# A change to a kernel

A Trainium2 kernel in raw Bass. Each change is traced through the code before it is run; then its result is given, and at the end why.

## The kernel

This version passes the check below. Parts that the changes do not touch are left out, as marked.

~~~python
from contextlib import ExitStack
import concourse.bass as bass
from concourse import mybir
P = 128
ALU = mybir.AluOpType
ACT = mybir.ActivationFunctionType
AXX = mybir.AxisListType.X
F32 = mybir.dt.float32
F32R = mybir.dt.float32r
F16 = mybir.dt.float16
I32 = mybir.dt.int32
NB, T, C = 128, 128, 384
GB = 4
NG = NB // GB
KC = C // P
NH, HD = 12, 32
HPC = P // HD
STACK = 3
NE = 3
GH = 32
H1_POOL = 2
VG = C + GH
EPS = 1e-5
H_SCALE = 2.0 ** 6
QK_SHIFT = 2.0 ** -13
EXP_BITS = 0x7F800000
EXP_ONE = 1 << 23
W_TOP = 13
TINY = 2.0 ** -40
A_SCALE = float(C) ** -0.5
B_SCALE = float(P) ** -0.5
MASKED = 1.0e30
A_RING, B_RING = 5, 3
EVAC = {"hT": "dve", "qk": "act", "v": "dve", "score": "dve", "turn": "act", "mix": "dve", "proj": "dve"}
RING = {"A": A_RING, "B": B_RING}
FIRST_STEPS = {}
ORDER_OF_STEPS = {
    "pe": """
        A.score.0.0 A.v.0 A.score.0.1 A.v.1 A.score.0.2 A.v.2 A.v.3 B.hT.0 B.hT.1 A.score.1.0 B.hT.2
# ... lines 40 to 75 left out
def parse(word):
    word, _, group = word.partition("@")
    stage, kind, *at = word.split(".")
    step = (stage, kind, *([int(n) for n in at] + [0, 0])[:2])
    return (step, int(group)) if group else step
def ahead(step):
    return step[0] == "A" and step[1] in ("hT", "qk", "stack")
def whole_program(engine):
    first = [parse(word) for word in FIRST_STEPS.get(engine, "").split()]
    order = [parse(word) for word in ORDER_OF_STEPS[engine].split()]
    program = list(first)
    for turn in range(2 if first else 0, NG + 2):
        for step in order:
            group = turn - (0 if ahead(step) else 1 if step[0] == "A" else 2)
            if 0 <= group < NG:
                program.append((step, group))
    return program
GATE_LINKS = 17
def evac_engine(step):
    return "dve" if step[:2] == ("A", "qk") else EVAC.get(step[1])
def count(group, per_group, k):
    return group * per_group + k
def build(nc, x, adj, wq, wk, wv, wo, a_bv, a_bo, wqk, bqk, wv2, wg1, wp, b_bv, bg1, wg2, bg2, b_bp,
          conv_w, conv_b, out):
    with ExitStack() as ctx:
        def sb(name, shape, dt=F32):
            return ctx.enter_context(nc.sbuf_tensor(name, shape, dt))
        def sem(name):
            return ctx.enter_context(nc.semaphore(name))
        bank = {s: [ctx.enter_context(nc.psum_tensor(f"{s}_bank{k}", [P, 512], F32)) for k in range(RING[s])]
                for s in "AB"}
        def parts(name, n, dt):
            return sb(f"{name}_hi", [P, KC, n], dt), sb(f"{name}_lo", [P, KC, n], dt)
        WQ, WK, WV, WQ2, WK2 = (parts(n, C, F16) for n in ("wq", "wk", "wv", "wq2", "wk2"))
        WO, WP = (parts(n, C, F32R) for n in ("wo", "wp"))
        WV2 = parts("wv2g", VG, F16)
        wmax, wtop, wscale, winv, hinv = (sb(n, [P, 6]) for n in ("wmax", "wtop", "wscale", "winv", "hinv"))
        wexp = sb("wexp", [P, 6], I32)
        s_unit = sb("s_unit", [P, 1])
        adj_unit = sb("adj_unit", [P, 1])
        s_kk = sb("s_kk", [P, 1])
        q2_unit = sb("q2_unit", [P, 1])
        conv_mid = sb("conv_mid", [P, 1])
        ident = sb("ident", [P, P])
# ... lines 120 to 127 left out
        wg2_row = sb("wg2_row", [P, NE, GH])
        bqk_col = sb("bqk_col", [P, 2 * KC])
        bq_neg = sb("bq_neg", [P, KC])
        conv_in = sb("conv_in", [P, 4])
        conv_neg = sb("conv_neg", [P, 4])
        conv_b0 = sb("conv_b0", [P, 1])
        xin = sb("xin", [P, GB, C])
        xres = sb("xres", [P, GB, C])
        h1 = sb("h1", [P, GB, C])
        hT_hi = sb("hT_hi", [P, KC, GB * T], F16)
        hT_lo = sb("hT_lo", [P, KC, GB * T], F16)
        q_parts, k_parts = ([sb(f"{n}_{p}", [P, KC, GB * T], F16) for p in ("hi", "lo")] for n in "qk")
        Qs = sb("Qs", [STACK * HD, NH, GB * T], F16)
        Ks = sb("Ks", [STACK * HD, NH, GB * T], F16)
        V = sb("V", [P, GB, C])
        S = [sb(f"S{k}", [P, NH, T]) for k in range(2)]
        raw_score = [sb(f"raw_score{k}", [P, HPC, T]) for k in range(KC)]
        PT = [sb(f"PT{k}", [P, HPC * T]) for k in range(KC)]
        oT_hi = [sb(f"oT_hi{k}", [P, KC, T], F32R) for k in range(2)]
        oT_lo = [sb(f"oT_lo{k}", [P, KC, T], F32R) for k in range(2)]
        adj2 = sb("adj2", [P, GB, T])
        bn1 = sb("bn1", [P, GB, 6])
        mv1 = sb("mv1", [P, GB, 2])
        ve1 = sb("ve1", [P, GB])
        rstd1 = sb("rstd1", [P, GB])
        nmean1 = sb("nmean1", [P, GB])
        smin = [sb(f"smin{k}", [P, NH]) for k in range(2)]
        smax = [sb(f"smax{k}", [P, NH]) for k in range(2)]
# ... lines 156 to 166 left out
        V2 = sb("V2", [P, GB, VG])
# ... lines 168 to 185 left out
        products = {s: sem(f"{s.lower()}_products") for s in ("A", "ahead", "B")}
        evacuated = {(s, e): sem(f"{s.lower()}_{e}_evacuated") for s in ("A", "ahead", "B") for e in ("act", "dve")
                     if (s, e) != ("ahead", "act")}
        hi_ready = {s: sem(f"{s.lower()}_hi_ready") for s in ("A", "ahead", "B")}
        consts_loaded = sem("consts_loaded")
        raw_loaded = [sem(f"raw_loaded{n}") for n in range(8)]
        consts_built, consts_zeroed = sem("consts_built"), sem("consts_zeroed")
        maxima, tops, scale_step, scales_ready = (sem(n) for n in ("maxima", "tops", "scale_step", "scales_ready"))
        qs_stacked, ks_stacked = sem("qs_stacked"), sem("ks_stacked")
        w_hi, w_lo, bias_scaled = sem("w_hi"), sem("w_lo"), sem("bias_scaled")
        x_loaded, adj_loaded, adj_scaled, stored = sem("x_loaded"), sem("adj_loaded"), sem("adj_scaled"), sem("stored")
        stats1, moments1, vareps1, rstd1_done, h1_ready = (sem(n) for n in (
            "stats1", "moments1", "vareps1", "rstd1_done", "h1_ready"))
        stats2, moments2, vareps2, rstd2_done, h2_ready = (sem(n) for n in (
            "stats2", "moments2", "vareps2", "rstd2_done", "h2_ready"))
        h1_share_ready = sem("h1_share_ready")
# ... lines 202 to 208 left out
        def counted(step):
            return "ahead" if ahead(step) else step[0]
        def ordinals(engine, kept):
            place, n = {}, dict.fromkeys(products, 0)
            for step, g in program[engine]:
                if kept(step):
                    n[counted(step)] += 1
                    place[step, g] = n[counted(step)]
            return place
        product_place = ordinals("pe", lambda step: True)
        evac_place = {e: ordinals(e, lambda step: evac_engine(step) == e) for e in ("act", "dve")}
        hi_place = ordinals("act", lambda step: step[1] in ("hT", "mix") or step[:2] == ("A", "qk"))
        ring = {s: [at for at in program["pe"] if at[0][0] == s] for s in "AB"}
        ring_place = {at: n for s in "AB" for n, at in enumerate(ring[s])}
        def bank_of(step, g):
            return bank[step[0]][ring_place[step, g] % RING[step[0]]]
        def wait_products(eng, step, g):
            eng.wait_ge(products[counted(step)], product_place[step, g])
        def wait_hi(eng, step, g):
            eng.wait_ge(hi_ready[counted(step)], hi_place[step, g])
        def wait_evacuated(eng, step, g):
            e = evac_engine(step)
            eng.wait_ge(evacuated[counted(step), e], evac_place[e][step, g])
        def wait_bank(eng, step, g):
            n = ring_place[step, g] - RING[step[0]]
            if n >= 0:
                wait_evacuated(eng, *ring[step[0]][n])
        def following(g):
            return g + 1
        def before(g):
            return g - 1
        def groups(eng, name, do):
            for step, g in program[name]:
                do(step, g, g == NG - 1)
        def dram_group(t, g):
            return t[g * GB:(g + 1) * GB].rearrange("b t c -> t b c")
        raw = [(wq, WQ, S[0], C, 0), (wk, WK, S[1], C, 1), (wv, WV, q2, C, 2), (wo, WO, k2, C, None),
               (wqk[:, :, 0:C], WQ2, x1, C, 3), (wqk[:, :, C:2 * C], WK2, x1res, C, 4), (wp, WP, h2, C, None),
               (wv2, WV2, V2, VG, 5)]
        def staged(t, n):
            flat = t[:].rearrange("p a b -> p (a b)")
            return flat[:, 0:KC * n].rearrange("p (c n) -> p c n", c=KC)
        rows = [(a_bv, bv_row[:]), (a_bo, bo_row[:]), (b_bv, bvg_row[:, 0:C]), (bg1, bvg_row[:, C:VG]),
                (b_bp, bp_row[:]), (bg2, bg2_row[:])]
        block = ctx.enter_context(nc.Block())
        @block.sync
        def _(sp):
            sp.dma_start(xin[:], dram_group(x, 0)).then_inc(x_loaded, 16)
            sp.dma_start(adj2[:], dram_group(adj, 0)).then_inc(adj_loaded, 16)
            def load_raw(n):
                src, _, stage, width, _ = raw[n]
                if n < 7:
                    sp.dma_start(staged(stage, width), src).then_inc(raw_loaded[n], 16)
                else:
                    sp.dma_start(staged(stage, width)[:, :, 0:C], src).then_inc(raw_loaded[n], 16)
                    sp.dma_start(staged(stage, width)[:, :, C:VG], wg1).then_inc(raw_loaded[n], 16)
            for n in range(3):
                load_raw(n)
            for src, dst in rows:
                sp.dma_start(dst, src.unsqueeze(0).broadcast_to([P, dst.shape[1]])).then_inc(consts_loaded, 16)
            sp.dma_start(wg2_row[:], wg2.unsqueeze(0).broadcast_to([P, NE, GH])).then_inc(consts_loaded, 16)
            sp.dma_start(bqk_col[:], bqk).then_inc(consts_loaded, 16)
            sp.dma_start(conv_in[:, 0:3], conv_w).then_inc(consts_loaded, 16)
            sp.dma_start(conv_in[:, 3:4], conv_b).then_inc(consts_loaded, 16)
            for n in range(3, 8):
                load_raw(n)
            def do(step, g, last):
                stage, kind, b, _ = step
                if (stage, kind) == ("A", "res") and not last:
                    sp.wait_ge(xres_ready, count(g, 1, 1))
                    sp.dma_start(xin[:], dram_group(x, following(g))).then_inc(x_loaded, 16)
                if (stage, kind) == ("A", "stack"):
                    wait_evacuated(sp, ("A", "qk", (b + 1) * KC - 1, 0), g)
                    if not g == 0:
                        wait_products(sp, ("A", "score", GB - 1, KC - 1), before(g))
                    src, dst, done = ((q_parts, Qs, qs_stacked), (k_parts, Ks, ks_stacked))[b]
                    heads = dst[:].rearrange("p (c j) t -> p c j t", c=KC)
                    for n in range(STACK):
                        part = src[n // 2 if b == 0 else n % 2]
                        for j in range(HPC):
                            sp.dma_start(heads[n * HD:(n + 1) * HD, :, j, :],
                                         part[j * HD:(j + 1) * HD, :, :]).then_inc(done, 16)
                if (stage, kind) == ("A", "adj") and not last:
                    wait_evacuated(sp, ("A", "score", GB - 1, KC - 1), g)
                    sp.dma_start(adj2[:], dram_group(adj, following(g))).then_inc(adj_loaded, 16)
                if (stage, kind) == ("B", "proj"):
                    wait_evacuated(sp, step, g)
                    sp.dma_start(out[g * GB + b], x1res[:, b, :]).then_inc(stored, 16)
            groups(sp, "sp", do)
            sp.wait_ge(stored, 16 * NB)
        @block.tensor
        def _(pe):
            pe.wait_ge(consts_built, 1)
            def three_pass(dst, left, right, wait_chunk=None):
                pairs = [(0, 0), (0, 1), (1, 0)]
                for c in range(KC):
                    if wait_chunk:
                        wait_chunk(c)
                    for n, (a, b) in enumerate(pairs):
                        mm = nc.tensor.matmul(dst, left(c)[a], right(c)[b], start=(c == 0 and n == 0),
                                              stop=(c == KC - 1 and n == 2))
                return mm
            def tok(b):
                return slice(b * T, (b + 1) * T)
            def do(step, g, last):
                stage, kind, b, c = step
                if kind not in EVAC:
                    return
                A = stage == "A"
                wait_bank(pe, step, g)
                dst = bank_of(step, g)
                wait_hT = (lambda c: wait_evacuated(pe, (stage, "hT", c, 0), g)) if b == 0 else None
# ... lines 321 to 331 left out
                elif kind == "qk":
                    if g == 0 and b % KC == 0:
                        pe.wait_ge(w_lo, (1 if A else 5) + b // KC)
                    W = ((WQ, WK) if A else (WQ2, WK2))[b // KC]
# ... lines 336 to 381 left out
                elif kind == "proj":
# ... lines 383 to 385 left out
                    L = (oT_hi[b % 2], oT_lo[b % 2]) if A else (yT_hi[b % 2], yT_lo[b % 2])
                    W = WO if A else WP
# ... lines 388 to 391 left out
        def _(act):
            def split_hi(n):
                _, (hi, _), stage, width, col = raw[n]
                act.wait_ge(raw_loaded[n], 32 if n == 7 else 16)
                if col is None:
                    ins = nc.scalar.activation(hi[:], staged(stage, width), ACT.Copy)
                else:
                    act.wait_ge(scales_ready, 1 + col // 3)
                    ins = nc.scalar.activation(hi[:], staged(stage, width), ACT.Copy, scale=wscale[:, col:col + 1])
                ins.then_inc(w_hi, 1)
            act.wait_ge(consts_built, 1)
            nc.scalar.activation(act_warm[:], ident[:, 0:1], ACT.Exp)
            for n in range(2):
                split_hi(n)
            def do(step, g, last):
                stage, kind, b, c = step
                A = stage == "A"
                src = bank_of(step, g) if kind in EVAC else None
                if kind == "hT":
                    wait_products(act, step, g)
                    nc.scalar.activation(hT_hi[:, b, :], src[:, :], ACT.Copy, scale=H_SCALE)\
                        .then_inc(hi_ready[counted(step)], 1)
                    if A and g == 0 and b == KC - 1:
                        split_hi(2)
                elif kind == "qk" and A:
                    wait_products(act, step, g)
                    if not g == 0:
                        act.wait_ge((qs_stacked, ks_stacked)[b // KC], count(g, 16 * STACK * HPC, 0))
                    dst = (q_parts, k_parts)[b // KC][0][:, b % KC, :]
                    nc.scalar.activation(dst, src[:, :], ACT.Copy,
                                         scale=-QK_SHIFT if b < KC else QK_SHIFT).then_inc(hi_ready["ahead"], 1)
                    if g == 0 and b == 2 * KC - 1:
                        for n in range(3, len(raw)):
                            split_hi(n)
                        act.wait_ge(w_lo, len(raw))
                        act.wait_ge(bias_scaled, 4)
                elif kind == "qk":
                    wait_products(act, step, g)
                    if b == 0:
                        nc.scalar.activation(q2raw[:], src[:, :], ACT.Identity, bias=bqk_col[:, 0:1],
# ... lines 432 to 470 left out
        def _(dve):
            def split_lo(n):
                _, (hi, lo), stage, width, col = raw[n]
                dve.wait_ge(w_hi, n + 1)
                if col is None:
                    ins = nc.vector.tensor_tensor(lo[:], staged(stage, width), hi[:].bitcast(F32), ALU.subtract)
                else:
                    ins = nc.vector.scalar_tensor_tensor(out=lo[:], in0=staged(stage, width),
                                                         scalar=wscale[:, col:col + 1], in1=hi[:],
                                                         op0=ALU.mult, op1=ALU.subtract)
                ins.then_inc(w_lo, 1)
            k_scale = [0]
            def link_scale(ins):
                ins.then_inc(scale_step, 1)
                k_scale[0] += 1
                dve.wait_ge(scale_step, k_scale[0])
            def weight_scales(half_of):
                cols = slice(3 * half_of, 3 * half_of + 3)
                for n, (_, _, stage, width, col) in enumerate(raw):
                    if col is not None and col // 3 == half_of:
                        dve.wait_ge(raw_loaded[n], 32 if n == 7 else 16)
                        ins = nc.vector.tensor_reduce(wmax[:, col:col + 1], staged(stage, width), mybir.AxisListType.XY,
                                                      ALU.max, apply_absolute_value=True)
                ins.then_inc(maxima, 1)
                if half_of == 0:
                    dve.wait_ge(rstd1_done, 1)
                    for b in range(H1_POOL, GB):
                        ins = nc.vector.tensor_scalar(h1[:, b, :], xin[:, b, :], mv1[:, b, 0:1], rstd1[:, b:b + 1],
                                                      ALU.subtract, ALU.mult)
                    ins.then_inc(h1_share_ready, 1)
                dve.wait_ge(tops, half_of + 1)
                link_scale(nc.vector.tensor_scalar(wtop[:, cols], wtop[:, cols], TINY, None, ALU.max))
                link_scale(nc.vector.tensor_scalar(wexp[:, cols], wtop[:, cols].bitcast(I32), EXP_BITS, None,
                                                   ALU.bitwise_and))
                link_scale(nc.vector.tensor_scalar(wscale[:, cols].bitcast(I32), wexp[:, cols], -1.0,
                                                   float((254 + W_TOP) * EXP_ONE), ALU.mult, ALU.add))
                link_scale(nc.vector.tensor_scalar(winv[:, cols].bitcast(I32), wscale[:, cols].bitcast(I32), -1.0,
                                                   float(254 * EXP_ONE), ALU.mult, ALU.add))
                link_scale(nc.vector.tensor_scalar(hinv[:, cols], winv[:, cols], 1.0 / H_SCALE, None, ALU.mult))
                if half_of == 0:
                    link_scale(nc.vector.tensor_tensor(s_kk[:], hinv[:, 0:1], hinv[:, 1:2], ALU.mult))
                    link_scale(nc.vector.tensor_scalar(s_unit[:], s_kk[:], A_SCALE / QK_SHIFT ** 2, None, ALU.mult))
                    link_scale(nc.vector.reciprocal(s_kk[:], s_unit[:]))
                    ins = nc.vector.tensor_scalar(adj_unit[:], s_kk[:], -2.0, None, ALU.mult)
                else:
                    ins = nc.vector.tensor_scalar(q2_unit[:], hinv[:, 3:4], -B_SCALE, None, ALU.mult)
                ins.then_inc(scales_ready, 1)
            def layernorm1(g):
                dve.wait_ge(x_loaded, count(g, 16, 16))
                for b in range(GB):
                    ins = nc.vector.bn_stats(bn1[:, b, :], xin[:, b, :])
                ins.then_inc(stats1, 1)
                dve.wait_ge(stats1, count(g, 1, 1))
                for b in range(GB):
                    ins = nc.vector.bn_aggr(mv1[:, b, :], bn1[:, b, :])
                ins.then_inc(moments1, 1)
            layernorm1(0)
            weight_scales(0)
            for n in range(2):
                split_lo(n)
            def other_weights():
                split_lo(3)
                weight_scales(1)
                dve.wait_ge(scales_ready, 2)
                dve.wait_ge(consts_loaded, 16 * (len(rows) + 4))
                nc.vector.tensor_scalar(bq_neg[:], bqk_col[:, 0:KC], -B_SCALE, None, ALU.mult).then_inc(bias_scaled, 1)
                nc.vector.tensor_scalar(conv_neg[:], conv_in[:], -B_SCALE, None, ALU.mult).then_inc(bias_scaled, 1)
                dve.wait_ge(bias_scaled, 2)
                nc.vector.scalar_tensor_tensor(out=conv_b0[:], in0=bqk_col[:, 0:1], scalar=conv_neg[:, 1:2],
                                               in1=conv_neg[:, 3:4], op0=ALU.mult, op1=ALU.add).then_inc(bias_scaled, 1)
                nc.vector.tensor_tensor(conv_mid[:], conv_neg[:, 1:2], hinv[:, 3:4], ALU.mult).then_inc(bias_scaled, 1)
                for n in range(4, len(raw)):
                    split_lo(n)
                dve.wait_ge(w_lo, len(raw))
                dve.wait_ge(consts_built, 1)
            def gate(part, g):
                k = [(0, 6, 11)[part]]
                def link(ins):
                    ins.then_inc(gate_step, 1)
                    k[0] += 1
                    dve.wait_ge(gate_step, count(g, GATE_LINKS, k[0]))
                def over_e(t):
                    return t[:].rearrange("p e b -> p b e")
                def each_e(col):
                    return col[:].unsqueeze(1).broadcast_to([P, NE, GB])
                logit, shifted, e1, gates, e2, lowest, sel = g_tmp
                lmax, esum, einv, gmin, wsum, winv = g_col
                v = nc.vector
                if part == 0:
                    wait_evacuated(dve, ("B", "v", GB - 1, 0), g)
                    link(v.tensor_scalar(g_hid[:], V2[:, :, C:VG], 0.0, None, ALU.max))
                    for e in range(NE):
                        ins = v.tensor_tensor(g_prod[:, e], g_hid[:],
                                              wg2_row[:, e, :].unsqueeze(1).broadcast_to([P, GB, GH]), ALU.mult)
                    link(ins)
                    link(v.tensor_reduce(sel[:], g_prod, AXX, ALU.add))
                    link(v.tensor_tensor(logit[:], sel[:], bg2_row[:].unsqueeze(2).broadcast_to([P, NE, GB]), ALU.add))
                    ins = v.tensor_reduce(lmax[:], over_e(logit), AXX, ALU.max)
                    link(ins)
                    v.tensor_tensor(shifted[:], logit[:], each_e(lmax), ALU.subtract).then_inc(gate_step, 1)
                elif part == 1:
                    dve.wait_ge(gate_exp, count(g, 2, 1))
                    link(v.tensor_reduce(esum[:], over_e(e1), AXX, ALU.add))
                    link(v.reciprocal(einv[:], esum[:]))
                    link(v.tensor_tensor(gates[:], e1[:], each_e(einv), ALU.mult))
                    link(v.tensor_reduce(gmin[:], over_e(gates), AXX, ALU.min))
                    v.tensor_tensor(sel[:], gates[:], each_e(gmin), ALU.not_equal)
                    v.tensor_tensor(lowest[:], gates[:], each_e(gmin), ALU.is_equal).then_inc(gate_step, 1)
                else:
                    dve.wait_ge(gate_step, count(g, GATE_LINKS, 11))
                    link(v.tensor_tensor(sel[:, 0:2, :], sel[:, 0:2, :], lowest[:, 1:3, :], ALU.max))
                    link(v.tensor_tensor(sel[:, 0, :], sel[:, 0, :], lowest[:, 2, :], ALU.max))
                    dve.wait_ge(gate_exp, count(g, 2, 2))
                    link(v.tensor_tensor(gates[:], e2[:], sel[:], ALU.mult))
                    link(v.tensor_reduce(wsum[:], over_e(gates), AXX, ALU.add))
                    link(v.reciprocal(winv[:], wsum[:]))
                    link(v.tensor_tensor(g_w[:], gates[:], each_e(winv), ALU.mult))
            def do(step, g, last):
                stage, kind, b, c = step
                A = stage == "A"
                src = bank_of(step, g) if kind in EVAC else None
                freed = evacuated[counted(step), "dve"]
                if kind == "hT":
                    wait_hi(dve, step, g)
                    nc.vector.scalar_tensor_tensor(out=hT_lo[:, b, :], in0=src[:, :], scalar=H_SCALE,
                                                   in1=hT_hi[:, b, :], op0=ALU.mult, op1=ALU.subtract)\
                        .then_inc(freed, 1)
                elif kind == "qk":
                    wait_hi(dve, step, g)
                    hi, lo = ((q_parts, k_parts)[b // KC][n][:, b % KC, :] for n in range(2))
                    nc.vector.scalar_tensor_tensor(out=lo, in0=src[:, :], scalar=-QK_SHIFT if b < KC else QK_SHIFT,
                                                   in1=hi, op0=ALU.mult, op1=ALU.subtract).then_inc(freed, 1)
                    if g == 0 and b == 0:
                        split_lo(2)
                    if g == 0 and b == 2 * KC - 1:
                        other_weights()
                elif kind == "mix":
                    wait_hi(dve, step, g)
                    hi, lo = (oT_hi[b % 2], oT_lo[b % 2]) if A else (yT_hi[b % 2], yT_lo[b % 2])
# ... lines 610 to 689 left out
        def _(pool):
# ... lines 691 to 699 left out
            def scale_adj(g):
                pool.wait_ge(adj_loaded, count(g, 16, 16))
                nc.gpsimd.tensor_scalar(adj2[:], adj2[:], adj_unit[:], 1.0, ALU.mult, ALU.mult).then_inc(adj_scaled, 1)
            def largest(n):
                pool.wait_ge(maxima, n + 1)
                nc.gpsimd.partition_all_reduce(wtop[:, 3 * n:3 * n + 3], wmax[:, 3 * n:3 * n + 3], P,
                                               bass.bass_isa.ReduceOp.max).then_inc(tops, 1)
            def layernorm1(g):
                pool.wait_ge(moments1, count(g, 1, 1))
                nc.gpsimd.tensor_scalar(nmean1[:], mv1[:, :, 0], -1.0, None, ALU.mult)
                nc.gpsimd.tensor_scalar(ve1[:], mv1[:, :, 1], EPS, None, ALU.add).then_inc(vareps1, 1)
                pool.wait_ge(vareps1, count(g, 1, 1))
                nc.gpsimd.tensor_tensor(rstd1[:], ve1[:], half[:], ALU.pow).then_inc(rstd1_done, 1)
                pool.wait_ge(rstd1_done, count(g, 1, 1))
                for b in range(H1_POOL if g == 0 else GB):
                    if g == 0 and b == 1:
                        largest(0)
                    ins = nc.gpsimd.tensor_scalar(h1[:, b, :], xin[:, b, :], nmean1[:, b:b + 1], rstd1[:, b:b + 1],
                                                  ALU.add, ALU.mult)
                ins.then_inc(h1_ready, 1)
            layernorm1(0)
            pool.wait_ge(scales_ready, 1)
            scale_adj(0)
            largest(1)
            pool.wait_ge(consts_loaded, 16 * (len(rows) + 4))
            pool.wait_ge(w_lo, len(raw))
            def do(step, g, last):
                stage, kind, b, c = step
                A = stage == "A"
                if kind == "res" and A:
                    if not g == 0:
                        wait_evacuated(pool, ("A", "proj", GB - 1, 0), before(g))
                    nc.gpsimd.tensor_tensor(xres[:], xin[:], bo_row[:].unsqueeze(1).broadcast_to([P, GB, C]),
                                            ALU.add).then_inc(xres_ready, 1)
                elif kind == "res":
                    wait_evacuated(pool, ("A", "proj", GB - 1, 0), g)
                    pool.wait_ge(moments2, count(g, GB, GB))
                    if not g == 0:
                        pool.wait_ge(stored, count(g, 16 * GB, 0))
                    nc.gpsimd.tensor_tensor(x1res[:], x1[:], bp_row[:].unsqueeze(1).broadcast_to([P, GB, C]),
                                            ALU.add).then_inc(x1res_ready, 1)
                elif kind == "norm" and A:
                    pool.wait_ge(row_factor, count(g, GB, b + 1))
                    for n in range(KC):
                        hs = slice(n * HPC, (n + 1) * HPC)
                        nc.gpsimd.tensor_tensor(S[b % 2][:, hs, :], S[b % 2][:, hs, :],
                                                rowf[b % 2][:, hs].unsqueeze(2).broadcast_to([P, HPC, T]),
                                                ALU.mult).then_inc(normed, 1)
                elif kind == "norm":
                    pool.wait_ge(row_factor2, count(g, GB, b + 1))
                    nc.gpsimd.tensor_tensor(S2[b % 2][:], S2[b % 2][:],
                                            row2f[b % 2][:].unsqueeze(2).broadcast_to([P, NE, T]),
                                            ALU.mult).then_inc(normed2, 1)
                elif kind == "ln2":
                    pool.wait_ge(moments2, count(g, GB, b + 1))
                    nc.gpsimd.tensor_scalar(nmean2[:, b:b + 1], mv2[:, b, 0:1], -1.0, None, ALU.mult)
                    nc.gpsimd.tensor_scalar(ve2[:, b:b + 1], mv2[:, b, 1:2], EPS, None, ALU.add).then_inc(vareps2, 1)
                    pool.wait_ge(vareps2, count(g, GB, b + 1))
                    nc.gpsimd.tensor_tensor(rstd2[:, b:b + 1], ve2[:, b:b + 1], half[:, 0:1],
                                            ALU.pow).then_inc(rstd2_done, 1)
                    pool.wait_ge(rstd2_done, count(g, GB, b + 1))
                    nc.gpsimd.tensor_scalar(h2[:, b, :], x1[:, b, :], nmean2[:, b:b + 1], rstd2[:, b:b + 1],
                                            ALU.add, ALU.mult).then_inc(h2_ready, 1)
                elif kind == "ln1" and not last:
                    wait_products(pool, ("A", "hT", KC - 1, 0), g)
                    layernorm1(following(g))
                elif kind == "adj" and not last:
                    scale_adj(following(g))
            groups(pool, "pool", do)
def kernel(**inputs):
# ... lines 770 to 772 left out
    def rows(w):
        w = np.asarray(w)
        return np.ascontiguousarray(w.reshape(w.shape[0] // P, P, w.shape[1]).transpose(1, 0, 2))
    def flat(name):
        return np.ascontiguousarray(np.asarray(inputs[name]).reshape(-1))
    a, f = "L0_gnn_", "L0_ffn_"
    wv2 = np.asarray(inputs[f + "Wv"]).transpose(1, 0, 2).reshape(C, C)
# ... lines 780 to 802 left out
    aps = {n: nc.dram_tensor(f"in_{n}", v.shape, F32, kind="ExternalInput").ap() for n, v in arrays.items()}
    out = nc.dram_tensor("out", (NB, T, C), F32, kind="ExternalOutput").ap()
# ... lines 805 to 808 left out
~~~

## The check

Each version is built for the chip and then run in the instruction-level simulator with its race detector on. The run must end, and the outputs must be finite and agree with the reference within bounds. A version can fail by a data race, a semaphore race, a deadlock, NaN or inf, wrong values, a read of memory that it has not written, or a refusal by the build. The simulator fills memory that was never written with NaN and refuses most reads of bytes that still belong to an earlier tile.

## Change 1, to the kernel above

~~~diff
--- before.py
+++ after.py
@@ -33,7 +33,45 @@
 A_RING, B_RING = 5, 3
 EVAC = {"hT": "dve", "qk": "act", "v": "dve", "score": "dve", "turn": "act", "mix": "dve", "proj": "dve"}
 RING = {"A": A_RING, "B": B_RING}
-FIRST_STEPS = {}
+FIRST_STEPS = {
+    "pe": """
+        W.turn.0@0 W.spread.0@0
+        A.hT.0@0 A.hT.1@0 A.hT.2@0 A.qk.0@0 A.qk.1@0 A.qk.2@0 A.qk.3@0 A.qk.4@0 W.turn.1@0 A.qk.5@0
+        W.spread.1@0 A.hT.0@1 A.hT.1@1 A.hT.2@1 A.v.0@0 A.v.1@0 A.v.2@0 A.v.3@0 A.qk.0@1
+        A.score.0.0@0 A.score.0.1@0 A.score.0.2@0 A.qk.1@1 A.score.1.0@0 A.qk.2@1
+        A.score.1.1@0 A.score.1.2@0 A.qk.3@1 A.turn.0.0@0 A.turn.0.1@0 A.turn.0.2@0 A.score.2.0@0 A.mix.0@0
+        A.score.2.1@0 A.score.2.2@0 A.qk.4@1 A.proj.0@0 A.turn.1.0@0 A.turn.1.1@0 A.turn.1.2@0
+        A.score.3.0@0 A.mix.1@0 A.score.3.1@0 A.score.3.2@0 A.qk.5@1 A.proj.1@0 A.turn.2.0@0
+        A.turn.2.1@0 A.turn.2.2@0 A.mix.2@0 A.proj.2@0 A.turn.3.0@0 A.turn.3.1@0 A.turn.3.2@0 A.mix.3@0 A.proj.3@0
+    """,
+    "act": """
+        W.hi.0@0 A.hT.0@0 A.hT.1@0 A.hT.2@0 W.hi.1@0 A.qk.0@0 A.qk.1@0 A.qk.2@0 A.qk.3@0 A.qk.4@0
+        W.hi.2@0 A.qk.5@0 A.hT.0@1 A.hT.1@1 A.hT.2@1 W.stack.1@0 W.hi.3@0 A.qk.0@1 A.score.0.0@0 A.score.0.1@0
+        A.qk.1@1 A.score.0.2@0 A.score.1.0@0 A.qk.2@1 A.score.1.1@0 A.score.1.2@0 A.qk.3@1
+        A.turn.0.0@0 A.turn.0.1@0 A.turn.0.2@0 A.score.2.0@0 A.mix.0@0 A.score.2.1@0 A.score.2.2@0 A.qk.4@1
+        A.turn.1.0@0 A.turn.1.1@0 A.turn.1.2@0 A.score.3.0@0 A.mix.1@0 A.score.3.1@0 A.score.3.2@0 A.qk.5@1
+        W.hi.4@0 A.turn.2.0@0 A.turn.2.1@0 A.turn.2.2@0 A.mix.2@0 W.hi.5@0 A.turn.3.0@0 A.turn.3.1@0
+        A.turn.3.2@0 A.mix.3@0 W.hi.6@0 W.hi.7@0
+    """,
+    "dve": """
+        W.max.0@0 W.max.1@0 W.share.0@0 W.scale.0@0 W.unit.0@0
+        W.lo.0@0 A.hT.0@0 A.hT.1@0 A.hT.2@0 W.lo.1@0 A.qk.0@0 W.max.2@0 A.qk.1@0 W.max.4@0 A.qk.2@0 W.max.5@0
+        A.qk.3@0 W.max.7@0 A.qk.4@0 W.scale.1@0 W.lo.2@0 A.qk.5@0 W.unit.1@0 A.ln1@0 W.bias.0@0 A.hT.0@1 A.hT.1@1
+        A.hT.2@1 A.v.0@0 A.v.1@0 W.lo.3@0 A.v.2@0 A.v.3@0 A.qk.0@1
+        A.score.0.0@0 A.score.0.1@0 A.smax.0.0@0 A.score.0.2@0 A.smax.0.1@0 A.qk.1@1 A.score.1.0@0 A.smax.0.2@0
+        A.norm.0@0 A.smax.1.0@0 A.qk.2@1 A.score.1.1@0 A.smax.1.1@0 A.score.1.2@0 A.smax.1.2@0 A.qk.3@1
+        A.norm.1@0 A.score.2.0@0 A.smax.2.0@0 A.mix.0@0 A.score.2.1@0 A.smax.2.1@0 A.score.2.2@0 A.smax.2.2@0
+        A.qk.4@1 A.proj.0@0 A.norm.2@0 A.score.3.0@0 A.smax.3.0@0 A.mix.1@0 A.score.3.1@0 A.smax.3.1@0
+        A.score.3.2@0 A.smax.3.2@0 A.qk.5@1 W.lo.4@0 A.proj.1@0 A.norm.3@0 A.ln2.0@0 A.ln2.1@0 A.mix.2@0 W.lo.5@0
+        A.proj.2@0 A.ln2.2@0 A.mix.3@0 W.lo.6@0 A.proj.3@0 A.ln2.3@0 W.lo.7@0
+    """,
+    "pool": """
+        A.res@0 A.ln1@0 A.norm.0@0 A.norm.1@0 A.norm.2@0 A.ln2.0@0 A.norm.3@0 A.adj@0 A.ln2.1@0 A.ln2.2@0 A.ln2.3@0
+    """,
+    "sp": """
+        A.res@0 A.stack.0@0 A.stack.1@0 A.adj@0 A.stack.0@1 A.stack.1@1
+    """,
+}
 ORDER_OF_STEPS = {
     "pe": """
         A.score.0.0 A.v.0 A.score.0.1 A.v.1 A.score.0.2 A.v.2 A.v.3 B.hT.0 B.hT.1 A.score.1.0 B.hT.2
@@ -111,6 +149,7 @@
         WV2 = parts("wv2g", VG, F16)
         wmax, wtop, wscale, winv, hinv = (sb(n, [P, 6]) for n in ("wmax", "wtop", "wscale", "winv", "hinv"))
         wexp = sb("wexp", [P, 6], I32)
+        top_col = sb("top_col", [4, 2])
         s_unit = sb("s_unit", [P, 1])
         adj_unit = sb("adj_unit", [P, 1])
         s_kk = sb("s_kk", [P, 1])
@@ -190,7 +229,8 @@
         consts_loaded = sem("consts_loaded")
         raw_loaded = [sem(f"raw_loaded{n}") for n in range(8)]
         consts_built, consts_zeroed = sem("consts_built"), sem("consts_zeroed")
-        maxima, tops, scale_step, scales_ready = (sem(n) for n in ("maxima", "tops", "scale_step", "scales_ready"))
+        maxima, maxima_turned, tops, tops_spread = (sem(n) for n in ("maxima", "maxima_turned", "tops", "tops_spread"))
+        scale_step, wscale_ready, scales_ready = (sem(n) for n in ("scale_step", "wscale_ready", "scales_ready"))
         qs_stacked, ks_stacked = sem("qs_stacked"), sem("ks_stacked")
         w_hi, w_lo, bias_scaled = sem("w_hi"), sem("w_lo"), sem("bias_scaled")
         x_loaded, adj_loaded, adj_scaled, stored = sem("x_loaded"), sem("adj_loaded"), sem("adj_scaled"), sem("stored")
@@ -215,7 +255,7 @@
                     n[counted(step)] += 1
                     place[step, g] = n[counted(step)]
             return place
-        product_place = ordinals("pe", lambda step: True)
+        product_place = ordinals("pe", lambda step: step[0] != "W")
         evac_place = {e: ordinals(e, lambda step: evac_engine(step) == e) for e in ("act", "dve")}
         hi_place = ordinals("act", lambda step: step[1] in ("hT", "mix") or step[:2] == ("A", "qk"))
         ring = {s: [at for at in program["pe"] if at[0][0] == s] for s in "AB"}
@@ -245,6 +285,7 @@
         raw = [(wq, WQ, S[0], C, 0), (wk, WK, S[1], C, 1), (wv, WV, q2, C, 2), (wo, WO, k2, C, None),
                (wqk[:, :, 0:C], WQ2, x1, C, 3), (wqk[:, :, C:2 * C], WK2, x1res, C, 4), (wp, WP, h2, C, None),
                (wv2, WV2, V2, VG, 5)]
+        scale_part = (slice(0, 2), slice(2, 6))
         def staged(t, n):
             flat = t[:].rearrange("p a b -> p (a b)")
             return flat[:, 0:KC * n].rearrange("p (c n) -> p c n", c=KC)
@@ -254,28 +295,23 @@
         @block.sync
         def _(sp):
             sp.dma_start(xin[:], dram_group(x, 0)).then_inc(x_loaded, 16)
-            sp.dma_start(adj2[:], dram_group(adj, 0)).then_inc(adj_loaded, 16)
             def load_raw(n):
                 src, _, stage, width, _ = raw[n]
-                if n < 7:
-                    sp.dma_start(staged(stage, width), src).then_inc(raw_loaded[n], 16)
-                else:
-                    sp.dma_start(staged(stage, width)[:, :, 0:C], src).then_inc(raw_loaded[n], 16)
-                    sp.dma_start(staged(stage, width)[:, :, C:VG], wg1).then_inc(raw_loaded[n], 16)
+                sp.dma_start(staged(stage, width), src).then_inc(raw_loaded[n], 16)
             for n in range(3):
                 load_raw(n)
-            for src, dst in rows:
+            for src, dst in rows[:2]:
                 sp.dma_start(dst, src.unsqueeze(0).broadcast_to([P, dst.shape[1]])).then_inc(consts_loaded, 16)
-            sp.dma_start(wg2_row[:], wg2.unsqueeze(0).broadcast_to([P, NE, GH])).then_inc(consts_loaded, 16)
-            sp.dma_start(bqk_col[:], bqk).then_inc(consts_loaded, 16)
-            sp.dma_start(conv_in[:, 0:3], conv_w).then_inc(consts_loaded, 16)
-            sp.dma_start(conv_in[:, 3:4], conv_b).then_inc(consts_loaded, 16)
-            for n in range(3, 8):
-                load_raw(n)
+            load_raw(3)
+            load_raw(6)
+            for src, dst in rows[2:5]:
+                sp.dma_start(dst, src.unsqueeze(0).broadcast_to([P, dst.shape[1]])).then_inc(consts_loaded, 16)
             def do(step, g, last):
                 stage, kind, b, _ = step
                 if (stage, kind) == ("A", "res") and not last:
                     sp.wait_ge(xres_ready, count(g, 1, 1))
+                    if g == 0:
+                        sp.wait_ge(h1_share_ready, 1)
                     sp.dma_start(xin[:], dram_group(x, following(g))).then_inc(x_loaded, 16)
                 if (stage, kind) == ("A", "stack"):
                     wait_evacuated(sp, ("A", "qk", (b + 1) * KC - 1, 0), g)
@@ -285,7 +321,7 @@
                     heads = dst[:].rearrange("p (c j) t -> p c j t", c=KC)
                     for n in range(STACK):
                         part = src[n // 2 if b == 0 else n % 2]
-                        for j in range(HPC):
+                        for j in range(HPC // 2 if g == 0 and b == 1 else HPC):
                             sp.dma_start(heads[n * HD:(n + 1) * HD, :, j, :],
                                          part[j * HD:(j + 1) * HD, :, :]).then_inc(done, 16)
                 if (stage, kind) == ("A", "adj") and not last:
@@ -312,6 +348,17 @@
                 return slice(b * T, (b + 1) * T)
             def do(step, g, last):
                 stage, kind, b, c = step
+                if stage == "W":
+                    n = scale_part[b].stop - scale_part[b].start
+                    if kind == "turn":
+                        pe.wait_ge(maxima, (2, 6)[b])
+                        nc.tensor.transpose(bank["B"][0][0:n, 0:P], wmax[:, scale_part[b]],
+                                            ident[:]).then_inc(maxima_turned, 1)
+                    else:
+                        pe.wait_ge(tops, b + 1)
+                        nc.tensor.matmul(bank["B"][1][:, 0:n], top_col[0:n, b:b + 1].broadcast_to([n, P]),
+                                         ident[0:n, 0:n], start=True, stop=True).then_inc(tops_spread, 1)
+                    return
                 if kind not in EVAC:
                     return
                 A = stage == "A"
@@ -396,23 +443,38 @@
                 if col is None:
                     ins = nc.scalar.activation(hi[:], staged(stage, width), ACT.Copy)
                 else:
-                    act.wait_ge(scales_ready, 1 + col // 3)
+                    act.wait_ge(wscale_ready, 1 if col < 2 else 2)
                     ins = nc.scalar.activation(hi[:], staged(stage, width), ACT.Copy, scale=wscale[:, col:col + 1])
                 ins.then_inc(w_hi, 1)
+            act.dma_start(bqk_col[:], bqk).then_inc(consts_loaded, 16)
+            act.dma_start(conv_in[:, 0:3], conv_w).then_inc(consts_loaded, 16)
+            act.dma_start(conv_in[:, 3:4], conv_b).then_inc(consts_loaded, 16)
+            act.dma_start(wg2_row[:], wg2.unsqueeze(0).broadcast_to([P, NE, GH])).then_inc(consts_loaded, 16)
+            act.dma_start(rows[5][1], rows[5][0].unsqueeze(0).broadcast_to([P, NE])).then_inc(consts_loaded, 16)
             act.wait_ge(consts_built, 1)
             nc.scalar.activation(act_warm[:], ident[:, 0:1], ACT.Exp)
-            for n in range(2):
-                split_hi(n)
+            act.dma_start(adj2[:], dram_group(adj, 0)).then_inc(adj_loaded, 16)
+            for n in (4, 5):
+                act.dma_start(staged(raw[n][2], C), raw[n][0]).then_inc(raw_loaded[n], 16)
+            act.dma_start(staged(V2, VG)[:, :, 0:C], wv2).then_inc(raw_loaded[7], 16)
+            act.dma_start(staged(V2, VG)[:, :, C:VG], wg1).then_inc(raw_loaded[7], 16)
             def do(step, g, last):
                 stage, kind, b, c = step
                 A = stage == "A"
                 src = bank_of(step, g) if kind in EVAC else None
-                if kind == "hT":
+                if kind == "hi":
+                    split_hi(b)
+                elif stage == "W":
+                    wait_evacuated(act, ("A", "qk", 2 * KC - 1, 0), g)
+                    heads = Ks[:].rearrange("p (c j) t -> p c j t", c=KC)
+                    for n in range(STACK):
+                        for j in range(HPC // 2, HPC):
+                            act.dma_start(heads[n * HD:(n + 1) * HD, :, j, :],
+                                          k_parts[n % 2][j * HD:(j + 1) * HD, :, :]).then_inc(ks_stacked, 16)
+                elif kind == "hT":
                     wait_products(act, step, g)
                     nc.scalar.activation(hT_hi[:, b, :], src[:, :], ACT.Copy, scale=H_SCALE)\
                         .then_inc(hi_ready[counted(step)], 1)
-                    if A and g == 0 and b == KC - 1:
-                        split_hi(2)
                 elif kind == "qk" and A:
                     wait_products(act, step, g)
                     if not g == 0:
@@ -420,12 +482,10 @@
                     dst = (q_parts, k_parts)[b // KC][0][:, b % KC, :]
                     nc.scalar.activation(dst, src[:, :], ACT.Copy,
                                          scale=-QK_SHIFT if b < KC else QK_SHIFT).then_inc(hi_ready["ahead"], 1)
-                    if g == 0 and b == 2 * KC - 1:
-                        for n in range(3, len(raw)):
-                            split_hi(n)
+                elif kind == "qk":
+                    if g == 0 and b == 0:
                         act.wait_ge(w_lo, len(raw))
                         act.wait_ge(bias_scaled, 4)
-                elif kind == "qk":
                     wait_products(act, step, g)
                     if b == 0:
                         nc.scalar.activation(q2raw[:], src[:, :], ACT.Identity, bias=bqk_col[:, 0:1],
@@ -484,30 +544,36 @@
                 ins.then_inc(scale_step, 1)
                 k_scale[0] += 1
                 dve.wait_ge(scale_step, k_scale[0])
-            def weight_scales(half_of):
-                cols = slice(3 * half_of, 3 * half_of + 3)
-                for n, (_, _, stage, width, col) in enumerate(raw):
-                    if col is not None and col // 3 == half_of:
-                        dve.wait_ge(raw_loaded[n], 32 if n == 7 else 16)
-                        ins = nc.vector.tensor_reduce(wmax[:, col:col + 1], staged(stage, width), mybir.AxisListType.XY,
-                                                      ALU.max, apply_absolute_value=True)
-                ins.then_inc(maxima, 1)
-                if half_of == 0:
-                    dve.wait_ge(rstd1_done, 1)
-                    for b in range(H1_POOL, GB):
-                        ins = nc.vector.tensor_scalar(h1[:, b, :], xin[:, b, :], mv1[:, b, 0:1], rstd1[:, b:b + 1],
-                                                      ALU.subtract, ALU.mult)
-                    ins.then_inc(h1_share_ready, 1)
-                dve.wait_ge(tops, half_of + 1)
-                link_scale(nc.vector.tensor_scalar(wtop[:, cols], wtop[:, cols], TINY, None, ALU.max))
+            def weight_max(n):
+                _, _, stage, width, col = raw[n]
+                dve.wait_ge(raw_loaded[n], 32 if n == 7 else 16)
+                nc.vector.tensor_reduce(wmax[:, col:col + 1], staged(stage, width), mybir.AxisListType.XY,
+                                        ALU.max, apply_absolute_value=True).then_inc(maxima, 1)
+            def h_share():
+                dve.wait_ge(rstd1_done, 1)
+                for b in range(H1_POOL, GB):
+                    ins = nc.vector.tensor_scalar(h1[:, b, :], xin[:, b, :], mv1[:, b, 0:1], rstd1[:, b:b + 1],
+                                                  ALU.subtract, ALU.mult)
+                ins.then_inc(h1_share_ready, 1)
+            def weight_scales(part):
+                cols = scale_part[part]
+                n = cols.stop - cols.start
+                dve.wait_ge(maxima_turned, part + 1)
+                nc.vector.tensor_reduce(top_col[0:n, part:part + 1], bank["B"][0][0:n, 0:P], AXX,
+                                        ALU.max).then_inc(tops, 1)
+                dve.wait_ge(tops_spread, part + 1)
+                link_scale(nc.vector.tensor_scalar(wtop[:, cols], bank["B"][1][:, 0:n], TINY, None, ALU.max))
                 link_scale(nc.vector.tensor_scalar(wexp[:, cols], wtop[:, cols].bitcast(I32), EXP_BITS, None,
                                                    ALU.bitwise_and))
-                link_scale(nc.vector.tensor_scalar(wscale[:, cols].bitcast(I32), wexp[:, cols], -1.0,
-                                                   float((254 + W_TOP) * EXP_ONE), ALU.mult, ALU.add))
+                nc.vector.tensor_scalar(wscale[:, cols].bitcast(I32), wexp[:, cols], -1.0,
+                                        float((254 + W_TOP) * EXP_ONE), ALU.mult, ALU.add).then_inc(wscale_ready, 1)
+                dve.wait_ge(wscale_ready, part + 1)
+            def weight_units(part):
+                cols = scale_part[part]
                 link_scale(nc.vector.tensor_scalar(winv[:, cols].bitcast(I32), wscale[:, cols].bitcast(I32), -1.0,
                                                    float(254 * EXP_ONE), ALU.mult, ALU.add))
                 link_scale(nc.vector.tensor_scalar(hinv[:, cols], winv[:, cols], 1.0 / H_SCALE, None, ALU.mult))
-                if half_of == 0:
+                if part == 0:
                     link_scale(nc.vector.tensor_tensor(s_kk[:], hinv[:, 0:1], hinv[:, 1:2], ALU.mult))
                     link_scale(nc.vector.tensor_scalar(s_unit[:], s_kk[:], A_SCALE / QK_SHIFT ** 2, None, ALU.mult))
                     link_scale(nc.vector.reciprocal(s_kk[:], s_unit[:]))
@@ -525,12 +591,7 @@
                     ins = nc.vector.bn_aggr(mv1[:, b, :], bn1[:, b, :])
                 ins.then_inc(moments1, 1)
             layernorm1(0)
-            weight_scales(0)
-            for n in range(2):
-                split_lo(n)
-            def other_weights():
-                split_lo(3)
-                weight_scales(1)
+            def scaled_biases():
                 dve.wait_ge(scales_ready, 2)
                 dve.wait_ge(consts_loaded, 16 * (len(rows) + 4))
                 nc.vector.tensor_scalar(bq_neg[:], bqk_col[:, 0:KC], -B_SCALE, None, ALU.mult).then_inc(bias_scaled, 1)
@@ -539,9 +600,7 @@
                 nc.vector.scalar_tensor_tensor(out=conv_b0[:], in0=bqk_col[:, 0:1], scalar=conv_neg[:, 1:2],
                                                in1=conv_neg[:, 3:4], op0=ALU.mult, op1=ALU.add).then_inc(bias_scaled, 1)
                 nc.vector.tensor_tensor(conv_mid[:], conv_neg[:, 1:2], hinv[:, 3:4], ALU.mult).then_inc(bias_scaled, 1)
-                for n in range(4, len(raw)):
-                    split_lo(n)
-                dve.wait_ge(w_lo, len(raw))
+                dve.wait_ge(bias_scaled, 4)
                 dve.wait_ge(consts_built, 1)
             def gate(part, g):
                 k = [(0, 6, 11)[part]]
@@ -589,8 +648,21 @@
                 stage, kind, b, c = step
                 A = stage == "A"
                 src = bank_of(step, g) if kind in EVAC else None
-                freed = evacuated[counted(step), "dve"]
-                if kind == "hT":
+                freed = evacuated[counted(step), "dve"] if stage != "W" else None
+                if kind == "lo":
+                    split_lo(b)
+                elif stage == "W":
+                    if kind == "max":
+                        weight_max(b)
+                    elif kind == "share":
+                        h_share()
+                    elif kind == "scale":
+                        weight_scales(b)
+                    elif kind == "unit":
+                        weight_units(b)
+                    else:
+                        scaled_biases()
+                elif kind == "hT":
                     wait_hi(dve, step, g)
                     nc.vector.scalar_tensor_tensor(out=hT_lo[:, b, :], in0=src[:, :], scalar=H_SCALE,
                                                    in1=hT_hi[:, b, :], op0=ALU.mult, op1=ALU.subtract)\
@@ -600,10 +672,6 @@
                     hi, lo = ((q_parts, k_parts)[b // KC][n][:, b % KC, :] for n in range(2))
                     nc.vector.scalar_tensor_tensor(out=lo, in0=src[:, :], scalar=-QK_SHIFT if b < KC else QK_SHIFT,
                                                    in1=hi, op0=ALU.mult, op1=ALU.subtract).then_inc(freed, 1)
-                    if g == 0 and b == 0:
-                        split_lo(2)
-                    if g == 0 and b == 2 * KC - 1:
-                        other_weights()
                 elif kind == "mix":
                     wait_hi(dve, step, g)
                     hi, lo = (oT_hi[b % 2], oT_lo[b % 2]) if A else (yT_hi[b % 2], yT_lo[b % 2])
@@ -700,10 +768,6 @@
             def scale_adj(g):
                 pool.wait_ge(adj_loaded, count(g, 16, 16))
                 nc.gpsimd.tensor_scalar(adj2[:], adj2[:], adj_unit[:], 1.0, ALU.mult, ALU.mult).then_inc(adj_scaled, 1)
-            def largest(n):
-                pool.wait_ge(maxima, n + 1)
-                nc.gpsimd.partition_all_reduce(wtop[:, 3 * n:3 * n + 3], wmax[:, 3 * n:3 * n + 3], P,
-                                               bass.bass_isa.ReduceOp.max).then_inc(tops, 1)
             def layernorm1(g):
                 pool.wait_ge(moments1, count(g, 1, 1))
                 nc.gpsimd.tensor_scalar(nmean1[:], mv1[:, :, 0], -1.0, None, ALU.mult)
@@ -712,17 +776,13 @@
                 nc.gpsimd.tensor_tensor(rstd1[:], ve1[:], half[:], ALU.pow).then_inc(rstd1_done, 1)
                 pool.wait_ge(rstd1_done, count(g, 1, 1))
                 for b in range(H1_POOL if g == 0 else GB):
-                    if g == 0 and b == 1:
-                        largest(0)
                     ins = nc.gpsimd.tensor_scalar(h1[:, b, :], xin[:, b, :], nmean1[:, b:b + 1], rstd1[:, b:b + 1],
                                                   ALU.add, ALU.mult)
                 ins.then_inc(h1_ready, 1)
             layernorm1(0)
             pool.wait_ge(scales_ready, 1)
             scale_adj(0)
-            largest(1)
             pool.wait_ge(consts_loaded, 16 * (len(rows) + 4))
-            pool.wait_ge(w_lo, len(raw))
             def do(step, g, last):
                 stage, kind, b, c = step
                 A = stage == "A"
@@ -734,7 +794,9 @@
                 elif kind == "res":
                     wait_evacuated(pool, ("A", "proj", GB - 1, 0), g)
                     pool.wait_ge(moments2, count(g, GB, GB))
-                    if not g == 0:
+                    if g == 0:
+                        pool.wait_ge(w_lo, len(raw))
+                    else:
                         pool.wait_ge(stored, count(g, 16 * GB, 0))
                     nc.gpsimd.tensor_tensor(x1res[:], x1[:], bp_row[:].unsqueeze(1).broadcast_to([P, GB, C]),
                                             ALU.add).then_inc(x1res_ready, 1)
@@ -751,6 +813,8 @@
                                             row2f[b % 2][:].unsqueeze(2).broadcast_to([P, NE, T]),
                                             ALU.mult).then_inc(normed2, 1)
                 elif kind == "ln2":
+                    if g == 0 and b == 0:
+                        pool.wait_ge(w_lo, 7)
                     pool.wait_ge(moments2, count(g, GB, b + 1))
                     nc.gpsimd.tensor_scalar(nmean2[:, b:b + 1], mv2[:, b, 0:1], -1.0, None, ALU.mult)
                     nc.gpsimd.tensor_scalar(ve2[:, b:b + 1], mv2[:, b, 1:2], EPS, None, ALU.add).then_inc(vareps2, 1)
~~~

### Trace

1. The diff, in its order.
- `FIRST_STEPS`: explicit orders for the five engines, with new `W` steps (`turn`, `spread`, `hi`, `max`, `share`, `scale`, `unit`, `lo`, `bias`, `stack`).
- `top_col` [4, 2]; semaphores `maxima_turned`, `tops_spread`, `wscale_ready`.
- `product_place` skips `W`; `scale_part` is columns 0:2 and 2:6.
- SP: fewer loads, a wait on `h1_share_ready`, half of the first K stack.
- PE: `W.turn` writes `bank["B"][0]`, `W.spread` writes `bank["B"][1]`.
- ACT: DMAs for constants, `adj2`, raw 4, 5, 7 and half of the K stack; `split_hi` becomes a step.
- DVE: weight maxima, scales, units, biases and `split_lo` become steps.
- Pool: `partition_all_reduce` and the early `w_lo` wait go; `w_lo` waits move into `res` and `ln2`.

2. Turn arithmetic. `for turn in range(2 if first else 0, NG + 2)` starts at 2, where ahead steps have group 2, other A steps group 1, B steps group 0. The first list holds ahead groups 0 and 1 and A group 0. Nothing is doubled or skipped among the listed steps.

3. Do the helper tables break on `W`? `evac_engine(("W","turn",..))` gives "act", but `W.turn` stands only in the PE list, while `evac_place` walks the act and dve lists. `W.hi`, `W.stack` and the DVE kinds are not in `EVAC`, so `counted` never indexes "W". `hi_place` takes only `hT`, `mix` and `A.qk`. `ring` filters on "A" and "B". No key error.

4. Scale chain, part 0. DVE runs `W.max.0`, `W.max.1` (maxima 2). PE `pe.wait_ge(maxima, (2, 6)[b])` passes; the transpose writes [2, 128] to B bank 0. DVE reduces it into `top_col[0:2, 0:1]`, tops 1. PE `W.spread.0` makes [128, 2] in B bank 1 from `top_col` and `ident[0:2, 0:2]`. DVE takes the maximum with TINY. Both PE operands are SBUF and the outputs PSUM, each within one bank. `wscale_ready` becomes 1 and ACT `W.hi.0` goes.

5. Part 1. PE `W.turn.1` follows `A.qk.4@0`; it wants maxima 6. DVE has max 0, 1, 2, 4, 5, 7 by then, the last before `A.qk.4@0`, so six. `W.spread.1` stands after `A.qk.5@0`, whose bank waits only for `A.qk.0@0`. DVE `W.scale.1` precedes its own `A.qk.5@0`, so no cycle. Reuse of B bank 0: PE passed `tops` 1 first, after DVE's read. Reuse of bank 1: tops 2 comes after DVE waited on its own scale link. Later B products depend on h2 and hence on DVE work after these reads. Closed.

6. Counting semaphores. `consts_loaded`: SP gives 2 + 3, ACT gives 5, total 10 × 16 = 160, the waited `16 * (len(rows) + 4)` = 160. `ks_stacked` in group 0: SP 3 × 2, ACT 3 × 2, so 12 × 16 = 192 = `16 * STACK * HPC`. Can group 1's increments mix in? ACT's K half of `A.qk` in group 1 waits for 192 first, and SP stacks group 1 only after that evacuation. Separate.

7. `w_hi` and `w_lo`: ACT does hi 0 to 7 in order, DVE lo 0 to 7 in order, each waiting for `n + 1`. The `wscale_ready` target is 1 for columns 0 and 1, else 2. Col 2's `W.hi.2` comes after `A.qk.4@0` on ACT, and `W.scale.1` does not need it. No cycle.

8. `xin`: SP's reload for group 1 waits `xres_ready` (Pool has finished its group 0 readers in program order before `res`) and `h1_share_ready` 1 for DVE's readers. Ordered.

9. Staging lifetimes, since the splits now run amid stage A of group 0. Raw 0 and 1 in S[0], S[1]: lo.0 and lo.1 precede any score, which needs qk, which needs `w_lo`. Raw 6 in h2: Pool's first `h2` write is behind `pool.wait_ge(w_lo, 7)`. Raw 5 in x1res: Pool's `res` waits for all eight.

10. Raw 4 is staged in `x1`. `staged` returns `flat[:, 0:KC * n]`, so elements 0 to 1151 of 4 × 384 = 1536, that is `x1[:, 0:3, :]`; chunk 0 of WQ2 lies exactly on `x1[:, 0, :]`. Who writes `x1[:, b, :]`? The evacuation lines of `proj` are left out, but Pool's `res` waits for `A.proj.3` before reading `x1`, and `A.res` waits for the previous group's `A.proj.3` before rewriting `xres`; the A.proj evacuation on DVE is thus the one that adds `xres` and fills `x1[:, b, :]`.

11. Is `A.proj.0@0` after the last reader of the staged weights? DVE's list reads `A.qk.4@1 A.proj.0@0 A.norm.2@0 ... A.qk.5@1 W.lo.4@0 A.proj.1@0`. So the evacuation to `x1[:, 0, :]` precedes `W.lo.4@0` on the same engine. ACT's `W.hi.4@0` stands after `A.qk.5@1`. Before the change, lo 4 to 7 all ran inside `other_weights()`, ahead of any proj; that protection is removed and nothing replaces it.

12. Race, or an ordered overwrite? PE's A ring from `A.proj.0@0`: proj.0, turn.1.0, turn.1.1, turn.1.2, score.3.0, mix.1, score.3.1, score.3.2, qk.5@1. With five banks, mix.1 waits for the evacuation of proj.0. PE then issues qk.5@1, and ACT waits for that product before `W.hi.4`. The write of `x1[:, 0, :]` therefore happens before both reads, on every schedule. The detector has nothing unordered here; the data are simply no longer weights.

13. What values follow? `wscale` has exponent 254 + 13 minus that of the weight maximum, taken earlier by `W.max.4` from the true weights, so the largest weight scales to between 2^13 and 2^14. fp16 ends near 2^16, so any residual value more than about 4 to 8 times the largest weight overflows. `x1` is the residual stream plus the attention output; the input draws are not printed, but values of order one beside weights of a few hundredths would scale beyond 10^5. Then `hi` is inf, `lo` is the finite product minus inf, and the q2 product combines inf with both signs into NaN. If the weights were as large as x1, the outcome would be finite wrong values.

14. Remaining places. k_parts' second reader, ACT's DMA of group 0, is covered by the 192 wait. Raw 7 in V2 is written again only by B.v, which needs WV2's parts; raw 2 and 3 in q2 and k2 are read before B starts. `adj2` is loaded by ACT before `scale_adj(0)`, behind `adj_loaded` 16.

15. Weighing. The certain fault is the overwrite of the staged WQ2 chunk 0 by `A.proj.0@0` before `W.hi.4` and `W.lo.4`. It is ordered, so not a race, and nothing stalls. The likely first sign is inf in `WQ2` and NaN after it, with wrong finite values the second possibility and a race a lesser one should the hidden lines differ in ordering.

Verdict before the run: it produces NaN or inf (chance of passing: 5 in 100).

### Result

The version failed with a data race.

~~~text
RaceCondition: Single-core race (core 0)
WRITE(hT_hi) without proper synchronization with prior op READ(hT_hi) which is PE instruction #84, but this WRITE is only synchronized with PE instructions through #74.
Prior Instruction I-1441 :  PE Matmult out=[dt.float32@A_bank2_set:[[512, 128], [1, 384]]] in=[dt.float16@wv_lo_set:[[1152, 128], [1, 384]], dt.float16@hT_hi_set:[[1536, 128], [1, 128]]] start_tensor_calc=False stop_tensor_calc=False tile_size=(128, 128) tile_position=(0, 0) 
Current Instruction I-20459 : ACT Activation wait:S[ahead_products]>=10 out=[dt.float16@hT_hi_set:[[1536, 128], [1, 512]]] in=[dt.float32@A_bank4_set:[[512, 128], [1, 512]], 0, 64, 0] func=ActivationFunctionType.Copy  update:S[ahead_hi_ready]++1
~~~

## Trying a fix

The `hT_hi` write waits only for `ahead_products` 10: three hT, six qk, then `A.hT.0@1`. The PE list places that product before `A.v.0@0` to `A.v.3@0`, which still read group 0. PE #84 is such a read; the ACT write is ordered through PE #74 only. The change's PE line set this off. The v steps must precede hT@1 on PE, and on DVE too: hT.1@1 then needs v.0's bank. Two like slips stand in the lists. As trace step 11 found, `A.proj.0@0` likely overwrites `x1` before raw 4 is split. Pool's `A.ln2.0@0` waits `w_lo` 7 before `A.norm.3@0`, yet DVE's `W.lo.6@0` follows `A.mix.3@0`, which likely needs that norm: a cycle. Reordering cures all three.

~~~diff
--- before.py
+++ after.py
@@ -38,5 +38,5 @@
         W.turn.0@0 W.spread.0@0
         A.hT.0@0 A.hT.1@0 A.hT.2@0 A.qk.0@0 A.qk.1@0 A.qk.2@0 A.qk.3@0 A.qk.4@0 W.turn.1@0 A.qk.5@0
-        W.spread.1@0 A.hT.0@1 A.hT.1@1 A.hT.2@1 A.v.0@0 A.v.1@0 A.v.2@0 A.v.3@0 A.qk.0@1
+        W.spread.1@0 A.v.0@0 A.v.1@0 A.v.2@0 A.v.3@0 A.hT.0@1 A.hT.1@1 A.hT.2@1 A.qk.0@1
         A.score.0.0@0 A.score.0.1@0 A.score.0.2@0 A.qk.1@1 A.score.1.0@0 A.qk.2@1
         A.score.1.1@0 A.score.1.2@0 A.qk.3@1 A.turn.0.0@0 A.turn.0.1@0 A.turn.0.2@0 A.score.2.0@0 A.mix.0@0
@@ -49,7 +49,7 @@
         W.hi.2@0 A.qk.5@0 A.hT.0@1 A.hT.1@1 A.hT.2@1 W.stack.1@0 W.hi.3@0 A.qk.0@1 A.score.0.0@0 A.score.0.1@0
         A.qk.1@1 A.score.0.2@0 A.score.1.0@0 A.qk.2@1 A.score.1.1@0 A.score.1.2@0 A.qk.3@1
-        A.turn.0.0@0 A.turn.0.1@0 A.turn.0.2@0 A.score.2.0@0 A.mix.0@0 A.score.2.1@0 A.score.2.2@0 A.qk.4@1
+        A.turn.0.0@0 A.turn.0.1@0 A.turn.0.2@0 A.score.2.0@0 A.mix.0@0 A.score.2.1@0 A.score.2.2@0 A.qk.4@1 W.hi.4@0
         A.turn.1.0@0 A.turn.1.1@0 A.turn.1.2@0 A.score.3.0@0 A.mix.1@0 A.score.3.1@0 A.score.3.2@0 A.qk.5@1
-        W.hi.4@0 A.turn.2.0@0 A.turn.2.1@0 A.turn.2.2@0 A.mix.2@0 W.hi.5@0 A.turn.3.0@0 A.turn.3.1@0
+        A.turn.2.0@0 A.turn.2.1@0 A.turn.2.2@0 A.mix.2@0 W.hi.5@0 A.turn.3.0@0 A.turn.3.1@0
         A.turn.3.2@0 A.mix.3@0 W.hi.6@0 W.hi.7@0
     """,
@@ -57,15 +57,15 @@
         W.max.0@0 W.max.1@0 W.share.0@0 W.scale.0@0 W.unit.0@0
         W.lo.0@0 A.hT.0@0 A.hT.1@0 A.hT.2@0 W.lo.1@0 A.qk.0@0 W.max.2@0 A.qk.1@0 W.max.4@0 A.qk.2@0 W.max.5@0
-        A.qk.3@0 W.max.7@0 A.qk.4@0 W.scale.1@0 W.lo.2@0 A.qk.5@0 W.unit.1@0 A.ln1@0 W.bias.0@0 A.hT.0@1 A.hT.1@1
-        A.hT.2@1 A.v.0@0 A.v.1@0 W.lo.3@0 A.v.2@0 A.v.3@0 A.qk.0@1
+        A.qk.3@0 W.max.7@0 A.qk.4@0 W.scale.1@0 W.lo.2@0 A.qk.5@0 W.unit.1@0 A.ln1@0 W.bias.0@0 A.v.0@0 A.v.1@0
+        A.v.2@0 A.v.3@0 A.hT.0@1 A.hT.1@1 A.hT.2@1 W.lo.3@0 A.qk.0@1
         A.score.0.0@0 A.score.0.1@0 A.smax.0.0@0 A.score.0.2@0 A.smax.0.1@0 A.qk.1@1 A.score.1.0@0 A.smax.0.2@0
         A.norm.0@0 A.smax.1.0@0 A.qk.2@1 A.score.1.1@0 A.smax.1.1@0 A.score.1.2@0 A.smax.1.2@0 A.qk.3@1
         A.norm.1@0 A.score.2.0@0 A.smax.2.0@0 A.mix.0@0 A.score.2.1@0 A.smax.2.1@0 A.score.2.2@0 A.smax.2.2@0
-        A.qk.4@1 A.proj.0@0 A.norm.2@0 A.score.3.0@0 A.smax.3.0@0 A.mix.1@0 A.score.3.1@0 A.smax.3.1@0
-        A.score.3.2@0 A.smax.3.2@0 A.qk.5@1 W.lo.4@0 A.proj.1@0 A.norm.3@0 A.ln2.0@0 A.ln2.1@0 A.mix.2@0 W.lo.5@0
+        A.qk.4@1 W.lo.4@0 A.proj.0@0 A.norm.2@0 A.score.3.0@0 A.smax.3.0@0 A.mix.1@0 A.score.3.1@0 A.smax.3.1@0
+        A.score.3.2@0 A.smax.3.2@0 A.qk.5@1 A.proj.1@0 A.norm.3@0 A.ln2.0@0 A.ln2.1@0 A.mix.2@0 W.lo.5@0
         A.proj.2@0 A.ln2.2@0 A.mix.3@0 W.lo.6@0 A.proj.3@0 A.ln2.3@0 W.lo.7@0
     """,
     "pool": """
-        A.res@0 A.ln1@0 A.norm.0@0 A.norm.1@0 A.norm.2@0 A.ln2.0@0 A.norm.3@0 A.adj@0 A.ln2.1@0 A.ln2.2@0 A.ln2.3@0
+        A.res@0 A.ln1@0 A.norm.0@0 A.norm.1@0 A.norm.2@0 A.norm.3@0 A.ln2.0@0 A.adj@0 A.ln2.1@0 A.ln2.2@0 A.ln2.3@0
     """,
     "sp": """
~~~

With all v products ahead of hT@1 on PE, the counted product 10 follows every old reader. Ordinals and banks are recomputed from the lists; hT.1@1 and hT.2@1 wait for v.0 and v.1, which DVE now evacuates first. Splitting raw 4 adds only a wait on `W.hi.4`, right after ACT's `A.qk.4@1`. Pool can finish norm.3 before waiting for `w_lo` 7. Left-out waits in score, mix or B steps are the remaining risk, so passing is likely but not sure. Chance of passing: 72 in 100.

The patched version failed with a data race.

~~~text
RaceCondition: Single-core race (core 0)
WRITE(x1) without proper synchronization with prior op READ(x1) which is DVE instruction #161, but this WRITE is only synchronized with DVE instructions through #158.
Prior Instruction I-26153 : DVE TensorScalarPtr wait:S[w_hi]>=5 out=[dt.float16@wq2_lo_set:[[1152, 128], [1, 1152]]] in=[dt.float32@x1_set:[[1536, 128], [1, 1152]], dt.float32@wscale_set+3:[[6, 128], [1, 1]], dt.float16@wq2_hi_set:[[1152, 128], [1, 1152]]] op0=AluOpType.mult reverse0=False op1=AluOpType.subtract reverse1=False apply_transpose=False is_tensor_scalar_addr=False is_scalar_tensor_tensor=True is_tensor_tensor_scan=False negate_second_output=False  update:S[w_lo]++1
[cut]
~~~

### A second try, on top of the first

The first fault is gone: no message names `hT_hi`. The new one was hidden and is exposed by where the first patch put `W.lo.4@0`. DVE #161 is that split, reading `x1` after `w_hi` 5. The writing instruction is cut, but it is likely the evacuation of `A.proj.0@0`, which `EVAC` gives to DVE and which now follows directly. The 158 is the DVE prefix that the write is ordered after. Program order on DVE alone does not count, so nothing orders the write after read #161. Before the change `other_weights()` closed the splits with `dve.wait_ge(w_lo, len(raw))`; the change removed that wait. DVE must wait for each split's own increment: split b is the (b+1)th, so the wait is `w_lo` b + 1, covering the other staged buffers too.

~~~diff
--- before.py
+++ after.py
@@ -652,4 +652,5 @@
                 if kind == "lo":
                     split_lo(b)
+                    dve.wait_ge(w_lo, b + 1)
                 elif stage == "W":
                     if kind == "max":
~~~

Only DVE increments `w_lo`, once per split and in order 0 to 7, so each new wait names an increment already issued and cannot deadlock. After it, `x1` may be overwritten: the split has finished, and the earlier `W.max.4` and ACT's `W.hi.4` lie before it. The remaining risk is another left-out step of the first group, or of stage B, that relied on the removed closing waits; passing looks more likely than not. Chance of passing: 77 in 100.

The patched version passed the check.

The run confirms the two repairs together; the version was not run on a chip. "Reordering cures all three" is false: the second try had to add the wait. That wait cures the `x1` race, but all eight splits get one and the message shows the need only for split 4. The `x1` writer and the Pool cycle were guessed from left-out lines, and no run tested the `A.ln2.0@0` hunk alone. Given up are, among others, group 1's hT ahead of group 0's v, and `A.ln2.0@0` ahead of `A.norm.3@0`.

## Why change 1 failed

The rule, from code and message: a wait on a later product orders a write behind a read only if that read is issued earlier. The Trainium skill's TensorE page says matmuls complete in program order. With `FIRST_STEPS` empty, the printed PE order put v first.

The second rule, as the race detector applies it: where nothing else orders the two, DVE must wait for its split's increment before overwriting what it read; the closing wait did that. The run shows what the detector asks for this write after a read on one engine, not that a chip would lose the weights there.

A chip could be harmed: group 0's V could use group 1's activations.

The trace in hindsight. No step visited the reuse of `hT_hi`. Step 2 checked only that steps were neither doubled nor skipped; step 9 followed staged weights, and step 14's remaining places omitted the hT buffers. It was assumed that moving `A.hT` of group 1 ahead of `A.v` of group 0 was harmless. The printed `wait_products(act, step, g)` and the PE list show otherwise.

Steps 10 to 12 hold up on the printed lines as a likely second fault. The evacuation itself is left out and the overwritten weights were never run, but the second message names a write of `x1` against the split of raw 4, which supports them. Step 11 saw that the old place of the splits was lost; it did not see that the closing `w_lo` wait went with it, so moving the split alone was not enough. Step 13's inf and NaN are not run, and step 15 wrongly ranked them above a race.

Step 15's "nothing stalls" speaks of the overwrite; read of the whole version it is likely false, and step 9 took `pool.wait_ge(w_lo, 7)` only as a guard. If the omitted `turn` lines wait for `normed`, as the names suggest, Pool's old order would deadlock. The patched version puts `A.norm.3@0` before `A.ln2.0@0`, but no run shows the cycle.

To carry over. When a hand-written schedule moves the next group's producer step ahead, list the current group's readers of its single-buffered output and check that what the writer waits for comes after the last of them. Then recheck that every engine's list follows the new bank order, and that a closing wait removed with the old order is replaced wherever one engine reads a buffer and then overwrites it and no other wait orders the two.
